# A change to a kernel

A Trainium2 kernel in raw Bass. Each change is traced through the code before it is run; then its result is given, and at the end why.

## The inputs

The reference program's inputs, by name, type and shape:

~~~text
L0_attn_x: float32 [2, 1024, 128]
L0_attn_Wqkv: float32 [128, 384]
L0_attn_Wo: float32 [128, 128]
L0_ffn_sg: float32 [352, 128]
L0_ffn_su: float32 [352, 128]
L0_ffn_sd: float32 [128, 352]
L0_ffn_rg: float32 [7, 352, 128]
L0_ffn_ru: float32 [7, 352, 128]
L0_ffn_rd: float32 [7, 128, 352]
L0_ffn_wr: float32 [7, 128]
L0_ffn_rb: float32 [7]
L1_attn_ln_gamma: float32 [128]
L1_attn_ln_beta: float32 [128]
L1_attn_W_qkv: float32 [384, 128]
L1_attn_b_qkv: float32 [384]
L1_attn_W_out: float32 [128, 128]
L1_attn_b_out: float32 [128]
L1_ffn_wq: float32 [128, 128]
L1_ffn_wk: float32 [128, 128]
L1_ffn_wv: float32 [128, 128]
L1_ffn_wp: float32 [128, 128]
L1_ffn_wo: float32 [128, 128]
L1_ffn_ln1_g: float32 [128]
L1_ffn_ln1_b: float32 [128]
L1_ffn_ln2_g: float32 [128]
L1_ffn_ln2_b: float32 [128]
L1_ffn_sel_w: float32 [128, 32]
L1_ffn_keys: float32 [32, 128, 128]
L1_ffn_values: float32 [32, 128, 128]
~~~

## The kernel

This version passes the check below. Parts that the changes do not touch are left out, as marked.

~~~python
from contextlib import ExitStack, contextmanager
import numpy as np
import concourse.bass as bass
from concourse import mybir
from concourse.alu_op_type import AluOpType as ALU
F32 = mybir.dt.float32
F32R = mybir.dt.float32r
BF16 = mybir.dt.bfloat16
ACT = mybir.ActivationFunctionType
AX = mybir.AxisListType
P = 128
NB, L = 2, 1024
# ... lines 13 to 16 left out
NG = TT // GT
# ... lines 18 to 25 left out
NE0, FI = 8, 352
FCH = [(0, 128), (128, 128), (256, 96)]
NE1 = 32
SLOTS = 4
# ... lines 30 to 41 left out
class Steps:
    def __init__(self, eng, sem):
        self.eng, self.sem, self.base, self.k, self.i, self.per = eng, sem, 0, 0, None, 0
    def now(self):
        return self.base + self.k if self.i is None else self.base + self.i * self.per + self.k
    def __call__(self, ins):
        ins.then_inc(self.sem, 1)
        self.k += 1
    def settle(self):
        self.eng.wait_ge(self.sem, self.now())
    @contextmanager
    def loop(self, trips, per):
        self.base, self.k, self.per = self.base + self.k, 0, per
        with self.eng.Fori(0, trips) as i:
            self.i = i
            yield i
        assert self.k == per, (self.k, per)
        self.base, self.k, self.i = self.base + trips * per, 0, None
def two_layers(nc, A, out):
    with ExitStack() as ctx:
# ... lines 62 to 67 left out
        def sem(name):
            return ctx.enter_context(nc.semaphore(name))
# ... lines 70 to 76 left out
        g_dram = nc.dram_tensor("g_dram", [NE1, TT * P], F32)
# ... lines 78 to 89 left out
        w_rt1 = sb("w_rt1", [P, NE1])
# ... lines 91 to 120 left out
        lg, lg2 = (BIG[:, k * 1024:k * 1024 + TT * (NE1 + 8)].rearrange("p (t x) -> p t x", t=TT) for k in range(2))
        gate = BIG[:, 2048:2048 + TT * NE1].rearrange("p (t x) -> p t x", t=TT)
        GTs = BIG[0:NE1, 4096:4096 + TT * P]
        m8 = sb("m8", [P, TT, 8])
        rp = sb("rp", [P, TT, 8])
        sm = sb("sm", [P, 2, TT])
        nil = sb("nil", [P, 1])
        gb = [Qs[:].rearrange("p s t -> p (s t)")[:, k * TT * P:(k + 1) * TT * P] for k in range(2)] + \
            [Ks[:].rearrange("p s t -> p (s t)")[:, TT * P:2 * TT * P]]
        wg = Ks[:].rearrange("p s t -> p (s t)")[:, 0:4 * FI].rearrange("p (s a f) -> p s a f", s=2, a=2)
        wd = Ks[:].rearrange("p s t -> p (s t)")[:, 4 * FI:4 * FI + 6 * P].rearrange("p (s c f) -> p s c f", s=2, c=3)
        h0 = BIG[:, 0:3 * GW].rearrange("p (c t) -> p c t", c=3)
        h0p = BIG_r[:, 3 * GW:15 * GW].rearrange("p (r a c t) -> p r a c t", r=2, a=2, c=3)
        sg = SRC[:].rearrange("p t d -> p (t d)")[:, 0:3 * GW].rearrange("p (c t) -> p c t", c=3)
        xw = rt
        xwp = [t[:].rearrange("p (a t) -> p a t", a=2) for t in (Eh, El)]
        wgp = [t.rearrange("p (r k f) -> p r k f", r=2, k=2) for t in (
            PR_r[:, 2:4, :].rearrange("p a t -> p (a t)")[:, 0:4 * FI],
            Vt_r[:].rearrange("p n k d -> p (n k d)")[:, 0:4 * FI])]
        wdp = rope_r[:].rearrange("p a t -> p (a t)")[:, 0:12 * P]\
            .rearrange("p (a r c f) -> p a r c f", a=2, r=2, c=3)
        we = Ks[:].rearrange("p s t -> p (s t)")[:, 0:4 * P].rearrange("p (s a f) -> p s a f", s=2, a=2)
        XTh, XTl = (t[:].rearrange("p a t -> p (a t)") for t in (Ah, Al))
        wsp = PR_r[:, 2:4, :].rearrange("p a (s k r f) -> p (a s) k r f", s=2, k=2, r=2)
        hf, hhi, hlo = (t[:, 4 * k * GW:4 * (k + 1) * GW].rearrange("p (a t) -> p a t", a=4)
                        for k, t in enumerate((BIG, BIG_r, BIG_r)))
        acc = PR[:].rearrange("p a (b t) -> p (a b) t", b=2)[:, 0:NG, :]
        x_in = [sem(f"x_in{g}") for g in range(NG)]
        w_in, rope_in, c_in = map(sem, "w_in rope_in c_in".split())
        stage = {e: sem(f"stage_{e}") for e in ("sp", "act", "pool", "pe", "dve")}
        own_dve, own_pool, own_act = sem("own_dve"), sem("own_pool"), sem("own_act")
        rs_in, rs_ok, rs_out, src_ok, xadd_ok = map(sem, "rs_in rs_ok rs_out src_ok xadd_ok".split())
        at_in = [sem(f"at_in{s}") for s in range(2)]
        atn_ok, wo_ok, var_ok, sd_ok, xn_ok, xT_ok, xs_ok, xs_used = map(
            sem, "atn_ok wo_ok var_ok sd_ok xn_ok xT_ok xs_ok xs_used".split())
        proj_ok, split_k, stq_out, stk_out, v_ok, xres = map(
            sem, "proj_ok split_k stq_out stk_out v_ok xres".split())
        qin_ok = sem("qin_ok")
        kin_ok, split_q, lgt_ok, ex_in, ex_ok, gate_ok, gtp_ok, gt_ok = map(
            sem, "kin_ok split_q lgt_ok ex_in ex_ok gate_ok gtp_ok gt_ok".split())
        w_out_ok = sem("w_out_ok")
        wp_in, table_in, table_split, wsplit = map(sem, "wp_in table_in table_split wsplit".split())
        qk_in = [sem(f"qk_in{s}") for s in range(SLOTS)]
        m_in = [sem(f"m_in{s}") for s in range(SLOTS)]
        o_out = [sem(f"o_out{s}") for s in range(2)]
        v_ready, s_done, max_done, mt_done, mt_copied = map(
            sem, "v_ready s_done max_done mt_done mt_copied".split())
        st_done, exp_done, pv_done, o_copied = map(
            sem, "st_done exp_done pv_done o_copied".split())
        pad_in, khi_ok, qhi_ok = map(sem, "pad_in khi_ok qhi_ok".split())
        ws_in = [sem(f"ws_in{s}") for s in range(2)]
        prep_ps, prep_mul, prep_add, prep_split = map(sem, "prep_ps prep_mul prep_add prep_split".split())
        rs_done, rmax, rexp, rt_done, rev_a, rev_d, rpv = map(
            sem, "rs_done rmax rexp rt_done rev_a rev_d rpv".split())
        ro_copied = sem("ro_copied")
        rv_ready = sem("rv_ready")
        ew_in = [sem(f"ew_in{s}") for s in range(2)]
        gb_in = [sem(f"gb_in{s}") for s in range(3)]
        gt_ok_a, gt_out, hlo_ok_d = map(sem, "gt_ok_a gt_out hlo_ok_d".split())
# ... lines 180 to 185 stand in the diff
        y_out = sem("y_out")
        block = ctx.enter_context(nc.Block())
        N_CONST = 7
        def meet(eng, me, k):
            if k not in MEETINGS:
                return
            k = MEETINGS.index(k) + 1
            eng.sem_inc(stage[me], 1)
            for other in stage:
                if other != me:
                    eng.wait_ge(stage[other], k)
        BACK = [2, 4, 6, 7]
        RING = [0, 1, 7]
        MEETINGS = [3, 4, 9, 10]
        STARTS = {"sp": o_out, "pe": [st_done, rt_done, rpv], "act": [rev_a, ro_copied], "dve": [rev_d]}
        def start(eng, me):
            for signal in STARTS[me]:
                eng.sem_inc(signal, 1)
        def count(n):
            return max(n, 0) if isinstance(n, int) else n
        @block.sync
        def _(e):
            start(e, "sp")
            x_t = A["x"].rearrange("(t p) d -> p t d", p=P)
            for g in range(NG):
                e.dma_start(X[:, GT * g:GT * g + GT, :], x_t[:, GT * g:GT * g + GT, :]).then_inc(x_in[g], 16)
                if g == 0:
                    e.dma_start(ident[:], A["ident"]).then_inc(w_in, 16)
                    e.dma_start(w_qkv[:, 0, :], A["w_qkv"][:, 0, :]).then_inc(w_in, 16)
            e.dma_start(rope[:], A["rope"]).then_inc(rope_in, 16)
            for d, src, w in ((q_stack, 0, L), (k_stack, 1, L), (w_stack, 0, 2 * P)):
                e.dma_start(d[:, MROW:KR, :], A["pad"][src:src + 1, :, 0:w].broadcast_to([NH, KR - MROW, w]))\
                    .then_inc(pad_in, 16)
            loads = [(w_qkv[:, 1:3, :], A["w_qkv"][:, 1:3, :]), (w_out[:], A["w_out"]), (cols[:], A["cols"]),
                     (rows[:], A["rows"]), (rel[:], A["rel"][:, 1:3, :]), (w_rt0[:], A["w_rt0"]), (w_rt1[:], A["w_rt1"])]
            for dst, src in loads:
                e.dma_start(dst, src).then_inc(c_in, 16)
            assert len(loads) == N_CONST
            def q_out(a, g):
                b, half = g // 2, g % 2
                if a == 0:
                    e.wait_ge(split_q, g + 1)
                else:
                    e.wait_ge(qin_ok, 4 * a + g + 1)
                d = q_stack[b * H:(b + 1) * H, :, half * GW:(half + 1) * GW]
                for c in range(TERMS):
                    e.dma_start(d[:, c * DH:(c + 1) * DH, :], hl[:, 0, Q_PARTS[c], :].bitcast(F32)).then_inc(stq_out, 16)
            def k_out(a, g):
                b, half = g // 2, g % 2
                if a == 0:
                    e.wait_ge(split_k, g + 1)
                else:
                    e.wait_ge(kin_ok, 4 * a + g + 1)
                d = k_stack[b * H:(b + 1) * H, :, half * GW:(half + 1) * GW]
                for c in range(TERMS):
# ... lines 241 to 265 left out
            def attention(a):
# ... lines 267 to 285 left out
                with e.Fori(0, NH // SLOTS - 1) as i:
# ... lines 287 to 300 left out
            def relative_attention():
                def position(i, s, last):
# ... lines 303 to 306 left out
                    if not last:
                        load_rel(n + 2, s)
                with e.Fori(0, NH // 2 - 1) as i:
# ... lines 310 to 321 left out
            def load_expert(k, x, s):
                if k == 0:
                    e.dma_start(wg[:, s, :, :], A["gu"][bass.ds(x, 1)].rearrange("x p a f -> (x p) a f"))\
                        .then_inc(ew_in[s], 16)
                    e.dma_start(wd[:, s, :, :], A["dn"][bass.ds(x, 1)].rearrange("x p c f -> (x p) c f"))\
                        .then_inc(ew_in[s], 16)
                else:
                    e.dma_start(we[:, s, :, :], A["kv"][bass.ds(x, 1)].rearrange("x p a f -> (x p) a f"))\
                        .then_inc(ew_in[s], 16)
# ... lines 331 to 340 left out
            def experts(k):
# ... lines 342 to 345 left out
                for x in range([NE0, NE1][k] - 2):
# ... lines 347 to 349 left out
                    if slots <= y < [NE0, NE1][k]:
                        e.wait_ge([xw_ok, hf_ok][k], NG * (y - slots) + NG)
                        load_gate(y, y % slots)
                if k == 1:
                    e.wait_ge(hf_ok, NG * (NE1 - 1 - slots) + NG)
                    load_gate(NE1 - 1, (NE1 - 1) % slots)
# ... lines 356 to 411 left out
        def _(e):
# ... lines 413 to 420 left out
            def front(f):
                a = {1: 0, 3: 1, 4: 2}.get(f)
                a2 = {0: 0, 2: 1, 3: 2}.get(f)
                def gates(g):
                    for t in range(GT):
                        m = transpose(PS[0:NE1, g, t * P:(t + 1) * P], gate[:, GT * g + t, :])
# ... lines 427 to 439 left out
                for g in range(NG):
# ... lines 441 to 458 left out
                    else:
                        w, ne = (w_rt0[:, 0:NE0 - 1], NE0 - 1) if f == 1 else (w_rt1[:], NE1)
                        for t in range(GT):
                            c = (GT * g + t) * NE1
# ... lines 463 to 468 left out
            def attention(a):
# ... lines 470 to 481 left out
                def turned(n, s, x):
                    if x < 3:
                        e.wait_ge(exp_done, 16 * (HB + n) + (1, 2, 2)[x])
                    elif x == 6:
                        e.wait_ge(mt_copied, HB + n + (1 if isinstance(n, int) and n == NH - 1 else 2))
# ... lines 487 to 492 left out
                def values(n, s, kt):
                    e.wait_ge(exp_done, 2 + 16 * (HB + n) + 2 * kt + 2)
                    if kt == 0:
                        e.wait_ge(v_ready, HB + n + 1)
                        if not (isinstance(n, int) and HB + n == 0):
# ... lines 498 to 502 left out
                def position(n, block, s, first=False, ahead=True, rows_next=True):
                    s2 = (s + 2) % SLOTS
                    e.wait_ge(m_in[s], 32 * (NH // SLOTS * a + block + 1))
                    for kt in range(QT):
# ... lines 507 to 512 left out
                        if kt < 2 and not first:
# ... lines 514 to 535 left out
                position(0, 0, 0, first=True)
                with e.Fori(0, NH // SLOTS - 1) as i:
# ... lines 538 to 543 left out
            def relative_attention():
                def prep(n, s, p):
                    if p == 0:
                        e.wait_ge(ws_in[s], 16 * (n // 2 + 1) if isinstance(n, int) else 16 * (n[0] + 1))
                        e.wait_ge(qk_in[s], 64 * (16 + 1 + (n // 2 if isinstance(n, int) else n[0])))
                    num = n if isinstance(n, int) else n[1]
# ... lines 550 to 567 left out
                def position(i, s, last):
                    n = 2 * i + s
                    end = last and s == 1
# ... lines 571 to 601 left out
                with e.Fori(0, NH // 2 - 1) as i:
# ... lines 603 to 615 left out
            def experts0():
                zero_acc(0)
                x_parts = (XTh, XTl)
                def down(v, par, tg, c):
                    lo, w = FCH[c]
                    e.wait_ge(lo_ok, 3 * v + c + 1)
                    m = three(bank(4 + tg), [wdp[0:w, par, r, c, :] for r in range(2)],
                              [h0p[0:w, r, tg % 2, c, :] for r in range(2)], False)
                    if c == 2:
                        m.then_inc(dn_ok, 1)
                def up(place, par, tg, c, k):
# ... lines 627 to 629 left out
                    three(PS[0:w, (6 * tg + place) % 4, :], [wgp[par][:, r, k, lo:lo + w] for r in range(2)], h, True)\
                        .then_inc([g_ps, u_ps][k], 1)
                def unit(x, par, tg, first, last):
                    v = NG * x + tg
                    if tg == 0:
                        e.wait_ge(w0_ok, x + 1)
                    e.wait_ge(h_ok, count(3 * v - 2))
                    up(0, par, tg, 0, 0)
                    e.wait_ge(h_ok, count(3 * v - 1))
                    up(1, par, tg, 1, 0)
                    par2, tg2 = (par, tg - 1) if tg else (1 - par, NG - 1)
                    before = not (first and tg == 0)
                    if before:
                        down(v - 1, par2, tg2, 0)
                    e.wait_ge(sg_ok, count(3 * v))
                    e.wait_ge(xlo_ok, v + 1)
                    up(2, par, tg, 0, 1)
                    if before:
                        down(v - 1, par2, tg2, 1)
                    e.wait_ge(h_ok, count(3 * v))
                    up(3, par, tg, 1, 1)
                    e.wait_ge(sg_ok, 3 * v + 1)
                    up(4, par, tg, 2, 0)
                    if before:
                        down(v - 1, par2, tg2, 2)
                    e.wait_ge(sg_ok, 3 * v + 2)
                    up(5, par, tg, 2, 1)
                for tg in range(NG):
                    unit(0, 0, tg, True, False)
                with e.Fori(0, NE0 // 2 - 1) as i:
                    for s in range(2):
                        for tg in range(NG):
                            unit(2 * i + 1 + s, 1 - s, tg, False, False)
                for tg in range(NG):
                    unit(NE0 - 1, 1, tg, False, True)
                for c in range(3):
                    down(NG * NE0 - 1, 1, NG - 1, c)
            def experts1():
                zero_acc(1)
                def values(s, tg):
                    three(bank(4 + tg), [wsp[:, s, 1, r, :] for r in range(2)], (hhi[:, tg, :], hlo[:, tg, :]), False)\
                        .then_inc(val_ok, 1)
# ... lines 672 to 676 left out
                def unit(i, s, tg):
                    x = SLOTS * i + s
                    v = NG * x + tg
                    early = isinstance(v, int) and v < 3
                    if tg == 0:
                        e.wait_ge(wsp_ok, x + 1)
                    if not (isinstance(v, int) and v < NG):
                        e.wait_ge(hf_ok, v - 3)
                    cols_ = slice(tg * GW, (tg + 1) * GW)
                    three(bank(tg), [wsp[:, s, 0, r, :] for r in range(2)],
                          (XTh[:, cols_], XTl[:, cols_]), True).then_inc(key_ps, 1)
                    if not early:
                        low_ready(x if tg == 3 else x - 1, (tg + 1) % NG)
                        values(s if tg == 3 else (s - 1) % SLOTS, (tg + 1) % NG)
                for s in range(SLOTS):
                    for tg in range(NG):
                        unit(0, s, tg)
                with e.Fori(0, NE1 // SLOTS - 1) as i:
                    for s in range(SLOTS):
                        for tg in range(NG):
                            unit(i + 1, s, tg)
                for tg in range(1, NG):
                    low_ready(NE1 - 1, tg)
# ... lines 700 to 716 left out
        def _(e):
# ... lines 718 to 723 left out
            def layernorm(src, dst, before, done):
                for t in range(GT):
                    own(e.bn_stats(st[:, t, :], src[:, t, :]))
                own.settle()
                for t in range(GT):
                    own(e.bn_aggr(mv[:, t, :], st[:, t, :]))
                own.settle()
# ... lines 731 to 735 left out
                own.settle()
# ... lines 737 to 743 left out
            def front(f):
# ... lines 745 to 753 left out
                def rows_in(g):
# ... lines 755 to 761 left out
                    if a is not None:
# ... lines 763 to 769 left out
                        own.settle()
                    if f in (2, 3):
                        layernorm(xg, sg_, u, src_ok)
                        own.settle()
# ... lines 774 to 788 left out
            def project(f, a2, g):
# ... lines 790 to 793 left out
                if f == 0:
# ... lines 795 to 799 left out
                    own.settle()
# ... lines 801 to 806 left out
                    own.settle()
# ... lines 808 to 830 left out
                own.settle()
                if g + 1 == NG:
                    e.wait_ge(v_ok, 4 * (a2 + 1))
            def route(f):
                m = f == 4
                ne, top = (NE1, 4) if m else (NE0 - 1, 2)
# ... lines 837 to 839 left out
                own.settle()
                own(e.memset(gate[:, :, 0:1], 1.0))
                own.settle()
# ... lines 843 to 847 left out
                if not m:
                    own(e.tensor_tensor(lg2[:, :, 0:ne], ps, rows[:, 2, 0:ne].unsqueeze(1).broadcast_to([P, TT, ne]),
                                        ALU.add))
                    own.settle()
                    own(e.tensor_reduce(sm[:, 0, :], lg2[:, :, 0:ne], AX.X, ALU.max))
                    own.settle()
# ... lines 854 to 856 left out
                    own.settle()
                    own(e.reciprocal(sm[:, 1, :], sm[:, 0, :]))
                    own.settle()
                    own(e.tensor_tensor(val, val, each(sm[:, 1, :]), ALU.mult))
                    own.settle()
                else:
# ... lines 863 to 865 left out
                    own.settle()
                    own(e.reciprocal(val, val))
                    own.settle()
                own.settle()
                for t in range(TT):
                    own(e.max(m8[:, t, :], lg[:, t, 0:ne + 8]))
                own.settle()
                own(e.tensor_copy(rp[:, :, 0:top], m8[:, :, 0:top]))
                own.settle()
                for t in range(TT):
                    own(e.match_replace(lg2[:, t, 0:ne + 8], rp[:, t, :], lg[:, t, 0:ne + 8], 0.0))
                own.settle()
                g0 = gate[:, :, 0:ne] if m else gate[:, :, 1:ne + 1]
                own(e.tensor_tensor(g0, val, lg2[:, :, 0:ne], ALU.subtract))
                own.settle()
                if not m:
                    own(e.tensor_reduce(sm[:, 0, :], g0, AX.X, ALU.add))
                    own.settle()
                    own(e.reciprocal(sm[:, 1, :], sm[:, 0, :]))
                    own.settle()
                    own(e.tensor_tensor(g0, g0, each(sm[:, 1, :]), ALU.mult))
                    own.settle()
                e.sem_inc(gate_ok, 1)
                for g in range(0, NG, 2):
                    e.wait_ge(gtp_ok, NG * m + g + 1)
                    e.tensor_copy(GTs[:, g * GW:(g + 1) * GW], PS[0:NE1, g, :]).then_inc(gt_ok, 1)
                e.wait_ge(gt_ok, 2 * (1 + m))
            def attention(a):
                HB = NH * a
                if a == 0:
                    e.wait_ge(c_in, 16 * N_CONST)
                    e.sem_inc(max_done, 2)
                def row_max(n, s, qt):
                    e.wait_ge(s_done, 8 * (HB + n) + qt + 1)
                    e.tensor_reduce(M[:, s, qt:qt + 1], PS[:, 2 + 2 * (qt % 2):4 + 2 * (qt % 2), :]
                                    .rearrange("p a b -> p (a b)"), AX.X, ALU.max, negate=True).then_inc(max_done, 1)
                with e.Fori(0, NH // SLOTS) as i:
                    for s in range(SLOTS):
                        for qt in range(QT):
                            row_max(SLOTS * i + s, s, qt)
                row_sums(a, 0)
            def relative_attention():
                def prep(n, s, p):
                    e.wait_ge(prep_ps, 4 * n + p + 1)
                    e.wait_ge(prep_add, 2 * n + p // 2)
                    e.tensor_tensor(tA[:, p % 2, :], bank(6), rel[:, p % 2, (p // 2) * GW:(p // 2 + 1) * GW],
                                    ALU.mult).then_inc(prep_mul, 1)
                def row_max(n, s, qt):
                    e.wait_ge(rs_done, 8 * n + qt + 1)
                    e.tensor_reduce(M[:, s, qt:qt + 1], PS[:, 2 * (qt % 2):2 * (qt % 2) + 2, :]
                                    .rearrange("p a b -> p (a b)"), AX.X, ALU.max, negate=True).then_inc(rmax, 1)
                def position(i, s, last):
                    n = 2 * i + s
                    end = last and s == 1
                    for qt in range(QT):
                        u = 8 * n + qt
                        if qt < 7:
                            row_max(n, s, qt + 1)
                        elif not end:
                            row_max(n + 1, 1 - s, 0)
                        e.wait_ge(rt_done, 1 + u + 1)
                        if qt == 0:
                            e.wait_ge(rpv, 1 + n)
                        e.tensor_copy(PQ[:, 4:8, qt * P:(qt + 1) * P], PS[:, 5, :].rearrange("p (k q) -> p k q", k=4))\
                            .then_inc(rev_d, 1)
                        if 2 <= qt < 6 and not end:
                            prep(n + 1, 1 - s, qt - 2)
                for p in range(4):
                    prep(0, 0, p)
                row_max(0, 0, 0)
                with e.Fori(0, NH // 2 - 1) as i:
                    for s in range(2):
                        position(i, s, False)
                position(NH // 2 - 1, 0, True)
                row_sums(2, 0)
                position(NH // 2 - 1, 1, True)
            def zero_acc():
# ... lines 943 to 954 stand in the diff
                def gated(v, x, par, tg, k):
                    if tg == 0:
                        e.wait_ge(gb_in[par], 16 * (k + 1))
                    e.wait_ge(xlo_ok, count(v - 1))
                    e.tensor_tensor(xw[:, tg % 2, :], XT[:, tg * GW:(tg + 1) * GW], gb[par][:, tg * GW:(tg + 1) * GW],
                                    ALU.mult).then_inc(xw_ok, 1)
                def unit(x, par, tg, k, last):
                    v = NG * x + tg
                    if not (last and tg == NG - 1):
                        if tg < NG - 1:
                            gated(v + 1, x, par, tg + 1, k)
                        else:
                            gated(v + 1, x + 1, 1 - par, 0, k)
                    for c, (lo, w) in enumerate(FCH):
                        e.wait_ge(u_ps, 3 * v + c + 1)
                        e.wait_ge(sg_ok, 3 * v + c + 1)
                        e.wait_ge(lo_ok, count(3 * v - 2 + c))
# ... lines 972 to 983 stand in the diff
                for tg in range(NG):
# ... lines 985 to 1006 stand in the diff
                    if not (isinstance(v, int) and v < NG):
                        if tg == NG - 1:
                            e.wait_ge(hlo_ok_d, x)
                        else:
                            e.wait_ge(hlo_ok, (NG - 1) * (x - 1) + tg + 1)
                    e.scalar_tensor_tensor(hf[:, tg, :], bank(tg), 0.0, gb[third[0]][:, tg * GW:(tg + 1) * GW],
# ... lines 1013 to 1025 stand in the diff
                for g in range(NG):
                    e.tensor_copy(acc[:, g, :], bank(4 + g)).then_inc(acc_ok, 1)
            def back_in(k, g):
                e.wait_ge(wo_ok, [4, 16][k] + g + 1)
                xg = X[:, GT * g:GT * g + GT, :].rearrange("p t d -> p (t d)")
                e.tensor_tensor(xg, xg, bank(BACK[g]), ALU.add).then_inc(xres, 1)
                e.wait_ge(xres, 4 * k + g + 1)
            def front2():
                back(0)
                front(2)
            def front3():
                e.wait_ge(wp_in, 16)
                own(e.tensor_copy(wpp[:, 0, :], wp32))
                own.settle()
                e.tensor_tensor(wpp[:, 1, :], wp32, wpp[:, 0, :].bitcast(F32), ALU.subtract).then_inc(wsplit, 1)
                front(3)
            plan = [lambda: front(0), lambda: attention(0), lambda: front(1), experts0, front2,
                    lambda: attention(1), front3, relative_attention, lambda: front(4), experts1]
            for k, run in enumerate(plan):
                run()
                meet(e, "dve", k + 1)
            back(1)
            for g in range(NG):
                back_in(1, g)
        @block.scalar
        def _(e):
            start(e, "act")
            norms = [0]
            def front(f):
                a2 = {0: 0, 2: 1, 3: 2}.get(f)
                def projected(g):
                    if a2 is None or g < 0:
                        return
                    b, half = g // 2, g % 2
                    pr = 5 * g if f == 0 else 20 + 12 * (a2 - 1) + 3 * g
                    if f == 0:
                        e.wait_ge(kin_ok, g + 1)
                        e.wait_ge(stk_out, 16 * TERMS * g)
                        e.activation(hl[:, 1, 0, :], kin[half], ACT.Copy).then_inc(khi_ok, 1)
                        e.wait_ge(qin_ok, g + 1)
                        e.wait_ge(stq_out, 16 * TERMS * g)
                        e.activation(hl[:, 0, 0, :], qk[:, 0, :], ACT.Copy).then_inc(qhi_ok, 1)
                    else:
                        e.wait_ge(proj_ok, pr + 1)
                        e.wait_ge(stk_out, 16 * TERMS * (4 * a2 + g))
                        if f == 2:
                            e.activation(hl[:, 1, 0, :], bank(3), ACT.Identity, bias=cols[:, 3:4]).then_inc(khi_ok, 1)
                        else:
                            e.activation(hl[:, 1, 0, :], bank(3), ACT.Copy).then_inc(khi_ok, 1)
                        e.wait_ge(proj_ok, pr + 2)
                        e.wait_ge(stq_out, 16 * TERMS * (4 * a2 + g))
                        if f == 2:
                            e.activation(hl[:, 0, 0, :], bank(1), ACT.Identity, bias=cols[:, 2:3]).then_inc(qhi_ok, 1)
                        else:
                            e.activation(hl[:, 0, 0, :], bank(1), ACT.Copy, scale=SCALE).then_inc(qhi_ok, 1)
                    if f != 2:
                        e.wait_ge(proj_ok, pr + (5 if f == 0 else 3))
                        e.activation(Vt[:, H * b:H * b + H, half * GT:half * GT + GT, :]
                                     .rearrange("p h t d -> p t h d"),
                                     PS[:, 5, :].rearrange("p (t h d) -> p t h d", t=GT, h=H), ACT.Copy)\
                            .then_inc(v_ok, 1)
                for g in range(NG):
# ... lines 1088 to 1095 left out
                    if f < 2:
                        e.activation(xTs[:], bank(0), ACT.Copy).then_inc(xs_ok, 1)
# ... lines 1098 to 1102 left out
                if f == 1:
                    e.wait_ge(ex_in, 1)
                    e.activation(lg[:, :, 0:NE0 - 1], lg[:, :, 0:NE0 - 1], ACT.Exp).then_inc(ex_ok, 1)
                if f == 4:
                    e.wait_ge(ex_in, 2)
                    e.activation(lg[:, :, 0:NE1], PS[:, 7, :].rearrange("p (t x) -> p t x", t=TT), ACT.Exp, scale=-1.0)\
                        .then_inc(ex_ok, 1)
                if f in (1, 4):
                    for g in range(1, NG, 2):
                        e.wait_ge(gtp_ok, NG * (f // 4) + g + 1)
                        e.activation(GTs[:, g * GW:(g + 1) * GW], PS[0:NE1, g, :], ACT.Copy).then_inc(gt_ok_a, 1)
                    e.wait_ge(gt_ok_a, 2 * (f // 4) + 2)
            def attention(a):
                HB = NH * a
                def evacuate(n, s, pairs):
                    e.wait_ge(pv_done, 4 + 8 * (HB + n + 1))
                    e.wait_ge(o_out[s % 2], 1 + 16 * (16 * a + pairs))
                    e.activation(Ob[:, s % 2, :], PS[:, 6, 0:256], ACT.Copy).then_inc(o_copied, 1)
                def max_copy(n, s):
                    e.wait_ge(mt_done, HB + n + 1)
                    e.activation(MT[:, s, :], PS[0:QT, RING[1], 0:P], ACT.Copy).then_inc(mt_copied, 1)
                def position(n, s, pairs, first=False, rows_next=True):
                    for x in range(16):
                        kt, qh = x // 2, x % 2
                        if x == 4:
                            if not first:
                                evacuate(n - 1, (s - 1) % SLOTS, pairs)
                            if rows_next:
                                max_copy(n + 1, (s + 1) % SLOTS)
                        e.wait_ge(st_done, 1 + 16 * (HB + n) + x + 1)
                        if qh == 0:
                            e.wait_ge(pv_done, 8 * (HB + n) + kt + 1)
                        e.activation(PR[:, kt % 4, qh * GW:(qh + 1) * GW], bank(RING[(x if x < 4 else x + 1) % 3]),
                                     ACT.Exp, scale=SCALE).then_inc(exp_done, 1)
                e.wait_ge(c_in, 16 * N_CONST)
                max_copy(0, 0)
                position(0, 0, 0, first=True)
                with e.Fori(0, NH // SLOTS - 1) as i:
                    for s in range(1, SLOTS + 1):
                        position(SLOTS * i + s, s % SLOTS, 2 * i + (s - 1) // 2)
                for s in range(1, SLOTS):
                    position(NH - SLOTS + s, s, NH // 2 - 2 + (s - 1) // 2, rows_next=s < 3)
                evacuate(NH - 1, 3, NH // 2 - 1)
            def relative_attention():
                def exp(n, s, qt, k):
                    e.wait_ge(rmax, k + 1)
                    e.wait_ge(rt_done, 1 + k - 1) if not isinstance(k, int) or k >= 1 else None
                    e.activation(PR[:, qt % 2, :], PS[:, 2 * (qt % 2):2 * (qt % 2) + 2, :]
                                 .rearrange("p a b -> p (a b)"), ACT.Exp, bias=M[:, s, qt:qt + 1]).then_inc(rexp, 1)
                def position(i, s, last):
                    n = 2 * i + s
                    end = last and s == 1
                    for qt in range(QT):
                        u = 8 * n + qt
                        e.wait_ge(rt_done, 1 + u + 1)
                        if qt == 0:
                            e.wait_ge(rpv, 1 + n)
                        e.activation(PQ[:, 0:4, qt * P:(qt + 1) * P], PS[:, 4, :].rearrange("p (k q) -> p k q", k=4),
                                     ACT.Copy).then_inc(rev_a, 1)
                        if qt < 7:
                            exp(n, s, qt + 1, u + 1)
                        elif not end:
                            exp(n + 1, 1 - s, 0, u + 1)
                    e.wait_ge(rpv, 1 + n + 1)
                    e.wait_ge(o_out[s], 1 + 16 * (16 * 2 + i))
                    e.activation(Ob[:, s, :], PS[:, 7, 0:256], ACT.Copy).then_inc(ro_copied, 1)
                exp(0, 0, 0, 0)
                with e.Fori(0, NH // 2 - 1) as i:
                    for s in range(2):
                        position(i, s, False)
                for s in range(2):
                    position(NH // 2 - 1, s, True)
            def experts0():
                def high(v, tg, c):
                    w = FCH[c][1]
                    e.wait_ge(h_ok, 3 * v + c + 1)
                    e.wait_ge(dn_ok, count(v - 1))
                    e.activation(h0p[0:w, 0, tg % 2, c, :], h0[0:w, c, :], ACT.Copy).then_inc(hi_ok, 1)
                def high_x(v, tg):
# ... lines 1182 to 1188 stand in the diff
                        e.wait_ge(g_ps, 3 * v + c + 1)
                        e.wait_ge(h_ok, count(3 * v - 2 + c))
                        e.activation(sg[0:w, c, :], PS[0:w, (6 * tg + [0, 1, 4][c]) % 4, :], ACT.Silu).then_inc(sg_ok, 1)
                    gate(0)
                    if not (first and tg == 0):
                        high(v - 1, (tg - 1) % NG, 2)
                    gate(1)
                    if not (last and tg == NG - 1):
                        high_x(v + 1, (tg + 1) % NG)
# ... lines 1198 to 1212 stand in the diff
                    e.wait_ge(hf_ok, v + 1)
# ... lines 1214 to 1229 stand in the diff
                run()
                meet(e, "act", k + 1)
        @block.gpsimd
        def _(e):
            own = Steps(e, own_pool)
            own(e.memset(nil[:], 0.0))
            own(e.memset(Va[:], 0.0))
            own.settle()
            own(e.memset(Va[:, :, :, DH:DH + 1], 1.0))
            own.settle()
            def copy(dst, src):
                zeros = nil[:, 0:1]
                for _ in range(len(src.shape) - 2):
                    zeros = zeros.unsqueeze(1)
                return e.tensor_tensor(dst, src, zeros.broadcast_to(list(src.shape)), ALU.add)
            def front(f):
                def residual(g):
                    if f not in (2, 3) or g >= NG:
                        return
                    xg = X[:, GT * g:GT * g + GT, :]
                    e.wait_ge(src_ok, 4 * (f - 2) + g + 1)
                    ins = e.tensor_tensor(xg, xg, SRC[:, GT * g:GT * g + GT, :], ALU.add)
                    if f == 2:
                        own(ins)
                        own.settle()
                        ins = e.tensor_tensor(xg, xg, rows[:, 1, :].unsqueeze(1).broadcast_to([P, GT, P]), ALU.add)
                    ins.then_inc(xadd_ok, 1)
                if f == 3:
                    e.wait_ge(table_in, 16)
                    own(copy(Eh[:], PR[:, 3, :]))
                    own.settle()
                    e.tensor_tensor(El[:], PR[:, 3, :], Eh[:].bitcast(F32), ALU.subtract).then_inc(table_split, 1)
                residual(0)
                for g in range(NG):
                    residual(g + 1)
                    if f == 0:
                        e.wait_ge(khi_ok, g + 1)
                        e.tensor_tensor(hl[:, 1, 1, :], kin[g % 2], hl[:, 1, 0, :].bitcast(F32), ALU.subtract)\
                            .then_inc(split_k, 1)
                        e.wait_ge(qhi_ok, g + 1)
                        e.tensor_tensor(hl[:, 0, 1, :], qk[:, 0, :], hl[:, 0, 0, :].bitcast(F32), ALU.subtract)\
                            .then_inc(split_q, 1)
                    elif f in (1, 4):
                        e.wait_ge(xs_ok, 4 * f + g + 1)
                        cols_ = slice(g * GW, (g + 1) * GW)
                        if f == 1:
                            own(copy(XT[:, cols_], xTs[:]))
                        own(copy(XTh[:, cols_], xTs[:]))
                        own.settle()
                        e.tensor_tensor(XTl[:, cols_], xTs[:], XTh[:, cols_].bitcast(F32), ALU.subtract)\
                            .then_inc(xs_used, 1)
                if f in (1, 4):
                    e.wait_ge(xs_used, [4, 8][f == 4])
            def value_slot(n, s, ready):
                copy(Va[:, s, :, 0:DH], Vt[:, bass.ds(n, 1), :, :].rearrange("p n k d -> p (n k) d"))\
                    .then_inc(ready, 1)
            def attention(a):
# ... lines 1287 to 1290 left out
                with e.Fori(0, NH // SLOTS - 1) as i:
# ... lines 1292 to 1295 left out
            def relative_attention():
                def add(n, s, h):
# ... lines 1298 to 1302 left out
                    own.settle()
# ... lines 1304 to 1310 left out
                with own.loop(NH // 2 - 1, 4) as i:
# ... lines 1312 to 1319 left out
            def experts0():
# ... lines 1321 to 1329 left out
                def unit(x, tg, first, last):
                    v = NG * x + tg
                    if not (first and tg == 0):
                        low(v - 1, (tg - 1) % NG, 2)
                    if not (last and tg == NG - 1):
                        low_x(v + 1, (tg + 1) % NG)
                    low(v, tg, 0)
                    low(v, tg, 1)
                low_x(0, 0)
                for tg in range(NG):
                    unit(0, tg, True, False)
                with e.Fori(0, NE0 // 2 - 1) as i:
                    for s in range(2):
                        for tg in range(NG):
                            unit(2 * i + 1 + s, tg, False, False)
                for tg in range(NG):
                    unit(NE0 - 1, tg, False, True)
                low(NG * NE0 - 1, NG - 1, 2)
            def experts1():
                with e.Fori(0, NE1 // SLOTS) as i:
# ... lines 1350 to 1359 left out
SHAPES = {
    "x": ([TT * P, P], F32), "ident": ([P, P], F32), "w_qkv": ([P, 3, 5 * P], F32),
    "rope": ([P, 2, L], F32), "w_out": ([P, 3, P], F32), "cols": ([P, 8], F32), "rows": ([P, 3, P], F32),
    "rel": ([P, 3, L], F32), "w_rt0": ([P, 8], F32), "w_rt1": ([P, NE1], F32),
    "wpT": ([P, 2 * P], F32), "pad": ([2, KR - MROW, L], F32),
    "gu": ([NE0, P, 2, FI], F32), "dn": ([NE0, P, 3, P], F32), "kv": ([NE1, P, 2, P], F32),
}
def layout(i):
# ... lines 1368 to 1383 left out
    rb[0:NE0 - 1] = i["L0_ffn_rb"]
    rows = np.broadcast_to(np.stack([b1[2 * P:3 * P], i["L1_attn_b_out"], rb])[None], (P, 3, P))
    w_rt0 = np.zeros((P, 8), np.float32)
    w_rt0[:, 0:NE0 - 1] = i["L0_ffn_wr"].T
# ... lines 1388 to 1391 left out
    dn = np.zeros((NE0, P, 3, P), np.float32)
# ... lines 1393 to 1420 left out
~~~

## The check

Each version is built for the chip and then run in the instruction-level simulator with its race detector on. The run must end, and the outputs must be finite and agree with the reference within bounds. A version can fail by a data race, a semaphore race, a deadlock, NaN or inf, wrong values, a read of memory that it has not written, or a refusal by the build. The simulator fills memory that was never written with NaN and refuses most reads of bytes that still belong to an earlier tile.

## Change 1, to the kernel above

~~~diff
--- before.py
+++ after.py
@@ -180,6 +180,7 @@
         acc_zero = sem("acc_zero")
         g_ps, u_ps, xw_ok, sg_ok, h_ok, dn_ok, acc_ok = map(
             sem, "g_ps u_ps xw_ok sg_ok h_ok dn_ok acc_ok".split())
+        whi_ok = sem("whi_ok")
         w0_ok, xhi_ok, xlo_ok, hi_ok, lo_ok = map(sem, "w0_ok xhi_ok xlo_ok hi_ok lo_ok".split())
         key_ps, hf_ok, hhi_ok, hlo_ok, wsp_ok, val_ok = map(
             sem, "key_ps hf_ok hhi_ok hlo_ok wsp_ok val_ok".split())
@@ -943,12 +944,8 @@
                 e.memset(acc[:, 0, :], 0.0).then_inc(acc_zero, 1)
             def experts0():
                 zero_acc()
-                def weights(x, par, k):
-                    e.wait_ge(ew_in[par], 32 * (k + 1))
-                    e.wait_ge(dn_ok, count(NG * (x - 1)))
-                    own(e.tensor_copy(wgp[par][:, 0], wg[:, par]))
-                    own(e.tensor_copy(wdp[:, par, 0], wd[:, par]))
-                    own.settle()
+                def weights(x, par):
+                    e.wait_ge(whi_ok, x + 1)
                     own(e.tensor_tensor(wgp[par][:, 1], wg[:, par], wgp[par][:, 0].bitcast(F32), ALU.subtract))
                     e.tensor_tensor(wdp[:, par, 1], wd[:, par], wdp[:, par, 0].bitcast(F32), ALU.subtract)\
                         .then_inc(w0_ok, 1)
@@ -972,12 +969,12 @@
                         e.tensor_tensor(h0[0:w, c, :], PS[0:w, (6 * tg + [2, 3, 5][c]) % 4, :], sg[0:w, c, :],
                                         ALU.mult).then_inc(h_ok, 1)
                         if c == 1 and tg == 1 and not last:
-                            weights(x + 1, 1 - par, k)
-                weights(0, 0, 0)
+                            weights(x + 1, 1 - par)
+                weights(0, 0)
                 gated(0, 0, 0, 0, 0)
                 for tg in range(NG):
                     unit(0, 0, tg, 0, False)
-                with own.loop(NE0 // 2 - 1, 6) as i:
+                with own.loop(NE0 // 2 - 1, 2) as i:
                     for s in range(2):
                         for tg in range(NG):
                             unit(2 * i + 1 + s, 1 - s, tg, i + 1, False)
@@ -985,22 +982,18 @@
                     unit(NE0 - 1, 1, tg, 0, True)
             def experts1():
                 e.memset(acc[:, 0, :], 0.0).then_inc(acc_zero, 1)
-                def weights(x, s, k):
-                    e.wait_ge(ew_in[s % 2], 16 * (NE0 + k + 1))
-                    if not (isinstance(x, int) and x < SLOTS):
-                        e.wait_ge(val_ok, NG * (x - SLOTS + 1))
-                    own(e.tensor_copy(wsp[:, s, :, 0, :], we[:, s % 2]))
-                    own.settle()
+                def weights(x, s):
+                    e.wait_ge(whi_ok, NE0 + x + 1)
                     e.tensor_tensor(wsp[:, s, :, 1, :], we[:, s % 2], wsp[:, s, :, 0, :].bitcast(F32), ALU.subtract)\
                         .then_inc(wsp_ok, 1)
                 def low(x):
                     e.wait_ge(hhi_ok, NG * x + NG)
                     e.tensor_tensor(hlo[:, NG - 1, :], hf[:, NG - 1, :], hhi[:, NG - 1, :].bitcast(F32), ALU.subtract)\
                         .then_inc(hlo_ok_d, 1)
-                def unit(x, s, tg, third, turn, last=False):
+                def unit(x, s, tg, third, last=False):
                     v = NG * x + tg
                     if tg == 1 and not (last and s == SLOTS - 1):
-                        weights(x + 1, (s + 1) % SLOTS, turn)
+                        weights(x + 1, (s + 1) % SLOTS)
                     e.wait_ge(key_ps, v + 1)
                     if tg == 0:
                         e.wait_ge(gb_in[third[0]], 16 * third[1])
@@ -1013,13 +1006,13 @@
                                            ALU.max, ALU.mult).then_inc(hf_ok, 1)
                     if tg == 0 and not (isinstance(v, int) and v == 0):
                         low(x - 1)
-                weights(0, 0, 0)
+                weights(0, 0)
                 for x in range(SLOTS):
                     for tg in range(NG):
-                        unit(x, x, tg, (x % 3, 4 + x // 3 + 1 if x % 3 < 2 else x // 3 + 1), (x + 1) // 2)
+                        unit(x, x, tg, (x % 3, 4 + x // 3 + 1 if x % 3 < 2 else x // 3 + 1))
                 for x in range(SLOTS, NE1):
                     for tg in range(NG):
-                        unit(x, x % SLOTS, tg, (x % 3, 4 + x // 3 + 1 if x % 3 < 2 else x // 3 + 1), (x + 1) // 2, x >= NE1 - SLOTS)
+                        unit(x, x % SLOTS, tg, (x % 3, 4 + x // 3 + 1 if x % 3 < 2 else x // 3 + 1), x >= NE1 - SLOTS)
                 low(NE1 - 1)
             def back(k):
                 e.wait_ge([dn_ok, val_ok][k], NG * [NE0, NE1][k])
@@ -1182,7 +1175,12 @@
                     e.wait_ge(xw_ok, v + 1)
                     e.wait_ge(u_ps, count(3 * v - 3))
                     e.activation(xwp[0][:, tg % 2, :], xw[:, tg % 2, :], ACT.Copy).then_inc(xhi_ok, 1)
-                def unit(x, tg, first, last):
+                def weights(x, par, k):
+                    e.wait_ge(ew_in[par], 32 * (k + 1))
+                    e.wait_ge(dn_ok, count(NG * (x - 1)))
+                    e.activation(wgp[par][:, 0], wg[:, par], ACT.Copy)
+                    e.activation(wdp[:, par, 0], wd[:, par], ACT.Copy).then_inc(whi_ok, 1)
+                def unit(x, tg, first, last, par, k):
                     v = NG * x + tg
                     def gate(c):
                         w = FCH[c][1]
@@ -1198,15 +1196,18 @@
                     high(v, tg, 0)
                     gate(2)
                     high(v, tg, 1)
+                    if tg == 0 and not last:
+                        weights(x + 1, 1 - par, k)
+                weights(0, 0, 0)
                 high_x(0, 0)
                 for tg in range(NG):
-                    unit(0, tg, True, False)
+                    unit(0, tg, True, False, 0, 0)
                 with e.Fori(0, NE0 // 2 - 1) as i:
                     for s in range(2):
                         for tg in range(NG):
-                            unit(2 * i + 1 + s, tg, False, False)
+                            unit(2 * i + 1 + s, tg, False, False, 1 - s, i + 1)
                 for tg in range(NG):
-                    unit(NE0 - 1, tg, False, True)
+                    unit(NE0 - 1, tg, False, True, 1, 0)
                 high(NG * NE0 - 1, NG - 1, 2)
             def experts1():
                 def high(v, tg):
@@ -1214,16 +1215,27 @@
                     if not (isinstance(v, int) and v < NG):
                         e.wait_ge(val_ok, v - NG + 1)
                     e.activation(hhi[:, tg, :], hf[:, tg, :], ACT.Copy).then_inc(hhi_ok, 1)
-                def unit(i, s, tg):
+                def weights(x, s, k):
+                    e.wait_ge(ew_in[s % 2], 16 * (NE0 + k + 1))
+                    if not (isinstance(x, int) and x < SLOTS):
+                        e.wait_ge(val_ok, NG * (x - SLOTS + 1))
+                    e.activation(wsp[:, s, :, 0, :], we[:, s % 2], ACT.Copy).then_inc(whi_ok, 1)
+                def unit(i, s, tg, last=False):
                     v = NG * (SLOTS * i + s) + tg
                     high(v, tg)
+                    if tg == 0 and not (last and s == SLOTS - 1):
+                        weights(SLOTS * i + s + 1, (s + 1) % SLOTS, 2 * i + (s + 1) // 2)
+                weights(0, 0, 0)
                 for s in range(SLOTS):
                     for tg in range(NG):
                         unit(0, s, tg)
-                with e.Fori(0, NE1 // SLOTS - 1) as i:
+                with e.Fori(0, NE1 // SLOTS - 2) as i:
                     for s in range(SLOTS):
                         for tg in range(NG):
                             unit(i + 1, s, tg)
+                for s in range(SLOTS):
+                    for tg in range(NG):
+                        unit(NE1 // SLOTS - 1, s, tg, True)
             plan = [lambda: front(0), lambda: attention(0), lambda: front(1), experts0, lambda: front(2),
                     lambda: attention(1), lambda: front(3), relative_attention, lambda: front(4), experts1]
             for k, run in enumerate(plan):
~~~

### Trace

1. The diff, hunk by hunk.
 - Semaphores: `whi_ok` is added.
 - DVE `experts0`: `weights` loses its waits on `ew_in` and `dn_ok` and its two high copies, and gains a wait on `whi_ok`. `own.loop` goes from 6 to 2 steps.
 - DVE `experts1`: the same for `wsp` and `we`. The `turn` argument disappears.
 - ACT `experts0`: a new `weights` writes `wgp[par][:, 0]` and `wdp[:, par, 0]`, and `unit` takes `par, k`.
 - ACT `experts1`: a new `weights` writes `wsp[:, s, :, 0, :]`. The loop shrinks by one turn and a peeled last turn is added.

2. Step count on DVE. `assert self.k == per` guards the loop. The old body had two `weights` calls of three `own` steps each, which gives the old 6, so nothing else in the body counts. The new call has one `own`, so the count is 2, as written. The semaphore base advances by `trips * per`, so later `settle` calls still match.

3. Operands. `wgp[par][:, 0]` is [P, 2, FI] and `wg[:, par]` is [P, 2, FI]. `wdp[:, par, 0]` and `wd[:, par]` are both [P, 3, P]. `wsp[:, s, :, 0, :]` and `we[:, s % 2]` are both [P, 2, P]. All are in SBUF, which ScalarE reads and writes, and an ACT Copy already produces `xwp[0]` in the same kind of view. The padded rows of the third chunk come from `dn = np.zeros((NE0, P, 3, P)`, so all 128 partitions of `wd` hold loaded data.

4. `ew_in` in experts0. `weights(0, 0, 0)` waits for 32 in slot 0, two loads of 16. `unit(0, 0, ..., 0, 0)` calls `weights(1, 1, 0)`, 32 in slot 1. Loop i=0: s=0 is expert 1 with par=1 and k=1, so `weights(2, 0, 1)` waits for 64 in slot 0, where experts 0 and 2 have landed. s=1 is expert 2 with par=0: `weights(3, 1, 1)`, 64 in slot 1. i=2: `weights(6, 0, 3)` and `weights(7, 1, 3)`, 128 each. Expert 7 is `last` and calls nothing. That makes eight `whi_ok` increments, and DVE waits for x+1, from 1 to 8.

5. Do the two activations in `weights` need a wait between them? They touch disjoint buffers. Only the second increments `whi_ok`, yet DVE reads both results. The Trainium skill's TensorE page calls ACT strict FIFO, and its PSUM page says that an engine-attached update fires on instruction completion. The second Copy is behind the first in that queue, so its completion covers the first.

6. Overwriting `wgp` and `wdp`. For expert x+1 ACT waits `dn_ok >= NG*x`. The increment number NG*x comes from `down(v - 1, par2, tg2, 2)` in PE's unit (x, 0), the last matmul of expert x-1 on either buffer. PE issued it after its wait `w0_ok >= x`, so DVE's subtractions for expert x-1 are also behind it. DVE writes the low half after `whi_ok`, which ACT raises after the same `dn_ok` wait, so the removed DVE wait is inherited. For x=1, `count(0)` gives 0 and the target half is fresh.

7. Can that ACT wait close a cycle? Take expert 3, tg 0, v=12: ACT waits `dn_ok >= 12` after `high(v, tg, 1)`. PE needs `sg_ok >= 37` for `up(4)`, which `gate(0)` supplied, then `lo_ok >= 36` for `down(11, .., 2)`. Pool's `low(11, .., 2)` opens its unit 12, and the matching `high(11, 3, 2)` precedes on ACT. The next `high_x` also precedes `weights`, so Pool's `low_x` is fed. Nothing here needs ACT past this point. DVE waits for `whi_ok >= 5` only in its unit (3, 1), after its c=1 product, and ACT's increment needs no product of that unit.

8. Can the DMA be behind ACT? The load lines between `for x in range(...)` and the gate test are left out. In the version that passes, DVE took its load wait inside unit (x, 1) with `xw_ok` at most NG*x+3. Gate waits are multiples of NG, so the load can need at most NG*x. At ACT's new place the gated product (x, 0), which is number NG*x+1, has already been consumed by `high_x`. The load is therefore not held by anything after ACT.

9. Overwriting `wg`. A reload that is gated on `w0_ok` is also behind ACT's reads, because DVE raises `w0_ok` after waiting `whi_ok`. The left-out load lines cannot be read, but the order through DVE is preserved for a gate on that semaphore.

10. Start of the phase. `wgp[0]` lies in PR rows 2:4, `wgp[1]` in `Vt_r`, and `wdp` in `rope_r`. `MEETINGS = [3, 4, 9, 10]` places a meeting of all five engines right before experts0 and experts1, so ACT's first write has behind it what the other engines had waited for in their stages. DVE's last act there is `e.wait_ge(gt_ok, ...)` after settled work, and `acc` uses PR rows 0:2, apart from the weights.

11. experts1 counts. Slot totals after experts0 are 4*32 = 128 = 16*8, so `16 * (NE0 + k + 1)` starts at 144. Unit (0, 0) gives expert 1, k=0, slot 1: 144. s=1 gives expert 2, k=1: 160 in slot 0. s=3 gives expert 4, k=2: 176 in slot 0 after experts 0, 2 and 4. In general k = (x)//2, as the old `turn` was. The loop runs i=0..5, experts 4 to 27, and the peeled turn gives 28 to 31. `weights` is skipped only for s=3 there. There are 32 increments, so `whi_ok` ends at 40, and DVE's last wait is 8+31+1 = 40.

12. `wsp` reuse and blocking. For expert 4, ACT waits `val_ok >= 4`, in unit (3, 0). PE finishes `values` for expert 0 in its unit (1, 2), long before. PE read `wsp` after `wsp_ok`, so DVE's earlier subtraction is behind it too. DVE in unit (x, 1) waits for `whi_ok`, raised after `high(x, 0)`, which needs `hf_ok >= NG*x+1` from DVE's own unit (x, 0), already issued, and `val_ok >= NG*(x-1)+1` from PE's unit (x-1, 3). That PE unit needs `hf_ok` NG*(x-1) and the low half of (x-1, 0), which rests on `high(x-1, 0)`, earlier on ACT. No cycle appears. The load's gate wait on `hf_ok` is bounded as in step 8: DVE formerly waited with NG*x+1 products done, and now ACT waits at the same count.

13. Weighing. `whi_ok` is raised by ACT alone and always rises, so no wait is met by a foreign increment. Values are the same copies and subtractions. The riskiest new access is ACT's write of `wgp[par][:, 0]` while PE may still use the previous expert's half. `e.wait_ge(dn_ok, count(NG * (x - 1)))` closes it. What remains is the left-out load code and the unincremented first Copy. The forecast is a pass.

Verdict before the run: it passes the check (chance of passing: 90 in 100).

### Result

The version passed the check. It also gave the right result on a Trainium2 chip.

## Why change 1 passed

A near version deadlocked:

~~~text
DeadlockException: Deadlock detected!
simulate(): machine quiescent with 14 timeline(s) still parked — deadlock:
  Core 0: DVE waits for ACT, ACT waits for DVE.
  The program has branches, so an instruction said to be still to come may never run.
  Core 0: DVE is stuck at I-7400 (TensorTensor, kernel.py:987): whi_ok (Sem203) is 9 and must be >= 10. ACT I-10163 (Activation, kernel.py:1222) would add 1, but comes 1 instruction after I-10161, where ACT is stuck; 10 more instructions would add to it.
  Core 0: ACT is stuck at I-10161 (Activati
~~~

From that version to this one:

~~~diff
--- before.py
+++ after.py
@@ -1224,5 +1224,5 @@
                     v = NG * (SLOTS * i + s) + tg
                     high(v, tg)
-                    if tg == 1 and not (last and s == SLOTS - 1):
+                    if tg == 0 and not (last and s == SLOTS - 1):
                         weights(SLOTS * i + s + 1, (s + 1) % SLOTS, 2 * i + (s + 1) // 2)
                 weights(0, 0, 0)
~~~

The fragile spot is where ACT calls `weights` in `experts1`. In DVE's `unit(x, ..., 1)` the call `weights(x + 1, (s + 1) % SLOTS)` stands before the `scalar_tensor_tensor` that raises `hf_ok` for that unit, so DVE first waits `whi_ok >= NE0 + x + 2`. ACT's `high(v, tg)` waits `hf_ok >= v + 1`. With `if tg == 0`, ACT passes `high` on `hf_ok >= NG*x + 1`, which DVE raised in its unit (x, 0). It then raises `whi_ok`, and DVE goes on.

The near version's `if tg == 1` puts `weights` after `high(NG*x + 1, 1)`, which needs `hf_ok >= NG*x + 2`, the product DVE issues only after its `whi_ok` wait. For x = 0, DVE needs 8 + 1 + 1 = 10, and only 8 + 1 = 9 are there. The message says so: `whi_ok` is 9 and must be >= 10, and the ACT instruction that would add 1 comes one after the one where ACT is stuck. That ACT wait is likely `hf_ok >= 2`; the message is cut off there. The deciding rule comes from the code: each engine's program order.

The trace in hindsight. The forecast was right. Step 12 decided it: `whi_ok` is "raised after `high(x, 0)`, which needs `hf_ok >= NG*x+1` from DVE's own unit (x, 0), already issued". At x = 0 that is 1, where the near version needs 2. Step 13 named the `dn_ok` overwrite as the riskiest access; the near version shows that the `hf_ok` and `whi_ok` order was at least as fragile.

Steps 8, 9 and 12 rest in part on left-out lines, among them the expert loads and, in step 12, `low_ready`. The passing run, and the right result on the chip, settle that no cycle arises through those lines as they stand. Step 5's first Copy without an increment rests on ACT's FIFO order and completion, from the skill pages.

To carry over. When a producing step moves to another engine behind a new semaphore, compare its place in that engine's loop with the consumer's wait: nothing the producer waits for earlier in its own program may come after that wait on the consumer's engine.
